# A change to a kernel

A Trainium2 kernel in raw Bass. Each change is traced through the code before it is run; then its result is given, and at the end why.

## The inputs

The reference program's inputs, by name, type and shape:

~~~text
x: float32 [384, 1024]
src: int32 [6528]
dst: int32 [6528]
edge_type_5: int32 [6528]
L0_gnn_edge_type_weights: float32 [4]
L0_gnn_wq: float32 [1024, 1024]
L0_gnn_bq: float32 [1024]
L0_gnn_wk: float32 [1024, 1024]
L0_gnn_bk: float32 [1024]
L0_gnn_wv: float32 [1024, 1024]
L0_gnn_bv: float32 [1024]
L0_gnn_wiq: float32 [1024, 1024]
L0_gnn_biq: float32 [1024]
L0_gnn_wik: float32 [1024, 1024]
L0_gnn_bik: float32 [1024]
L0_gnn_wiv: float32 [1024, 1024]
L0_gnn_biv: float32 [1024]
L0_gnn_wo: float32 [1024, 1024]
L0_gnn_bo: float32 [1024]
L0_ffn_clip_x: float32 [1]
L0_ffn_clip_down: float32 [1]
L0_ffn_w_gate: float32 [352, 1024]
L0_ffn_w_up: float32 [352, 1024]
L0_ffn_w_down: float32 [1024, 352]
~~~

## The kernel

This version passes the check below. Parts that the changes do not touch are left out, as marked.

~~~python
from contextlib import ExitStack
import concourse.bass as bass
from concourse import mybir
F32 = mybir.dt.float32
F32R = mybir.dt.float32r
BF16 = mybir.dt.bfloat16
F16 = mybir.dt.float16
I32 = mybir.dt.int32
ALU = mybir.AluOpType
ACT = mybir.ActivationFunctionType
X_AXIS = mybir.AxisListType.X
AXES = (X_AXIS, mybir.AxisListType.XY)
P = 128
N = 384
NT = N // P
C = 1024
KT = C // P
D = 64
HC = C // 2
E = 6528
EC = 56
GROUPS = 13
LISTS = 3
PER_LIST = E // P // LISTS
I_F = 352
I_TILES = [(0, P), (P, P), (2 * P, I_F - 2 * P)]
IT = len(I_TILES)
RING = 4
STAGE = 4
PIECES = [slice(q * C // 4, (q + 1) * C // 4) for q in range(4)]
CV, CIV, CQ, CK, CPAIR, CO = 0, 8, 16, 24, 32, 48
CHUNKS = 56
BACK = 30
AHEAD = 2
MAGIC = 1.5 * 2.0 ** 23
HALF = 1536.0
HALF_BITS = 0x6600
NO_EDGE = -1e30
QMAX = 127.0
LN_EPS = 1e-5
SCALE = 1.0 / D ** 0.5
BIAS_V, BIAS_Q, BIAS_K, BIAS_IQ, BIAS_IK, BIAS_IV = (KT * i for i in range(6))
def gnn_ffn(nc, x, weights, biases, bias_o, edge_cols, edge_rows, edge_w, clips,
            w_gate_up, w_down, codes, out):
    with ExitStack() as ctx:
        def sb(name, shape, dt):
            return ctx.enter_context(nc.sbuf_tensor(name, shape, dt))
        def sem(name):
            return ctx.enter_context(nc.semaphore(name))
        X = sb("X", [P, NT, C], F32)
        XT = [sb(f"XT{i}", [P, KT, N], F32R) for i in range(2)]
        AT = [sb(f"AT{i}", [P, KT, N], F32R) for i in range(2)]
        QT = [sb(f"QT{i}", [P, KT, N], F32R) for i in range(2)]
        V2 = sb("V2", [P, NT, C], F32)
        stage = sb("stage", [P, STAGE, C], F32)
        ring = [sb(f"ring{i}", [P, RING, C], F32R) for i in range(2)]
        scratch = sb("scratch", [P, 3 * NT * N], F32)
        PT = [[sb(f"PT{h}{i}", [P, NT, N], F32R) for i in range(2)] for h in range(2)]
        Q2 = [[sb(f"Q2{b}{i}", [P, N], F32R) for i in range(2)] for b in range(2)]
        K2 = [sb(f"K2{i}", [P, N], F32R) for i in range(2)]
        ROWS = [slice(h * D, h * D + D) for h in range(2)]
        VA = [sb(f"VA{h}", [P, NT, P], F32R) for h in range(2)]
        guT = sb("guT", [P, KT, 2 * I_F], BF16)
        wdT = sb("wdT", [P, IT, C], BF16)
        ident = sb("ident", [P, P], F32)
        wide = sb("wide", [P, 5 * P], BF16)
        tri = sb("tri", [P, P], BF16)
        place = sb("place", [P, EC], I32)
        last_stats = sb("last_stats", [P, 3, 6], F32)
        bounds = sb("bounds", [P, 4], F32)
        bias = sb("bias", [P, 6 * KT], F32)
        edges = sb("edges", [P, 3, EC], I32)
        erow = sb("erow", [2 * EC, P], I32)
        rows = sb("rows", [2 * EC, P], F16)
        sel = sb("sel", [2 * EC, EC], F16)
        later = sb("later", [P, 8, P], BF16)
        turner = sb("turner", [P, P], F16)
        minus = sb("minus", [P, 1], F32)
        fsc = sb("fsc", [P, 3, 2 * 4, 2], F32)
        ecol = sb("ecol", [P, 8, EC], F32)
# ... lines 81 to 94 left out
        PS = ctx.enter_context(nc.psum_tensor("PS", [P, 8, HC], F32))
        PROJ, TPOSE, OUT = 0, 2, 1
        def score_bank(p, h, m):
            return 2 + h * NT + m if p < 7 else 2 + (2 * m + h) % 4
        def turn_bank(p, h, m):
            return 2 + h * NT + m if p < 7 else 2 + (h * NT + m) % 4
        INNER_V = ((7, 6, 5), (0, 1, 4))
        KEYS = 4
        gu_in = [V2[:, 0:2, HC:C], scratch[:, 0:C].rearrange("p (b c) -> p b c", b=2), V2[:, 0:2, 0:HC]]
        dn_in = [V2[:, 2, HC:HC + I_F], scratch[:, C:C + I_F], V2[:, 2, 0:I_F]]
        gu_half = [a.bitcast(F16).rearrange("p b (c two) -> p b c two", two=2)[:, :, :, 0] for a in gu_in]
        dn_half = [a.bitcast(F16).rearrange("p (c two) -> p c two", two=2)[:, :, 0] for a in dn_in]
        FFN_BUF = (2, 0, 1, 2, 0, 1, 0, 1)
        FFN_LANDED = (32, 32, 32, 48, 64, 64, 96, 80)
        SM = [scratch[:, h * NT * N:(h + 1) * NT * N].rearrange("p (t n) -> p t n", t=NT) for h in range(2)]
        mask = scratch[:, 2 * NT * N:3 * NT * N].rearrange("p (t n) -> p t n", t=NT)
        bo_bc = scratch[:, C + I_F:2 * C + I_F]
        at = KT * N // 2
        xqT = scratch[:, 0:at].bitcast(BF16).rearrange("p (k n) -> p k n", k=KT)
        hq = scratch[:, at:at + IT * N // 2].bitcast(BF16).rearrange("p (i n) -> p i n", i=IT)
        at += IT * N // 2
        units = [area.rearrange("p (k n) -> p k n", k=4)
                 for area in [V2[:, u // 2, u % 2 * HC:(u % 2 + 1) * HC] for u in range(4)]
                 + [stage[:, 1, u * HC:(u + 1) * HC] for u in range(2)]]
        sig, hid = V2[:, :, 0:N], V2[:, :, HC:HC + N]
        down_t = [sig[:, j, :] for j in range(NT)] + [stage[:, 0:2, :].rearrange("p s c -> p (s c)")[:, j * N:(j + 1) * N]
                                                      for j in range(KT - NT)]
        blank = scratch[:, 3 * C:3 * C + N].rearrange("p (a n) -> p a n", a=1)
        gu_ps = PS[:, 2, :].bitcast(F16).rearrange("p (k i) -> p k i", k=KT)
        dn_ps = PS[:, 3, :].bitcast(F16)[:, 0:IT * P].rearrange("p (i o) -> p i o", i=IT)
        WO, GATE, UP, DOWN, RED = ((0, 6), (7, 4), (5, (2, 4))), (2, 5, 1), (0, 7, 3), ((6, 2, 5, 1), (4, 0, 7, 3)), (5, 4)
        TURNED = ((1, 0, 7), (3, 6, 4))
        V_BANK = (7, 6, 0, 1, 0, 1, 0, 1)
        FIRST = (4, 5, 6, 0, 1, 2, 3, 7)
        def x_turned(k):
            return PS[:, k, 0:N].rearrange("p (m n) -> p m n", m=NT) if k < 7 else PS[:, 4:4 + NT, N:HC]
        xt_tile = [[XT[i][:, k, :].rearrange("p (m n) -> p m n", m=NT) for k in range(KT)] for i in range(2)]
        def wo_chunk(c):
            if c < RING:
                return [ring[i][:, c, :] for i in range(2)]
            area, at_c = (QT, (c - RING) * C) if c < 7 else (AT, 0)
            return [area[i][:, :, :].rearrange("p k n -> p (k n)")[:, at_c:at_c + C] for i in range(2)]
        def turned(hf, m):
            return PS[:, TURNED[hf][m], :].rearrange("p (k n) -> p k n", k=4)
        stage_in = [sem(f"stage_in{i}") for i in range(STAGE)]
        w_high = sem("w_high")
# ... lines 141 to 163 left out
        codes_blank = [sem(f"codes_blank{b}") for b in range(LISTS)]
        place_ready = sem("place_ready")
        scattered = [sem(f"scattered{b}") for b in range(LISTS)]
        code_back = sem("code_back")
        pool_chain = sem("pool_chain")
        key_full = sem("key_full")
        key_used = sem("key_used")
        ffn_in = [sem(f"ffn_in{i}") for i in range(3)]
        iv_full = sem("iv_full")
        ffn_q = sem("ffn_q")
        ffn_full = sem("ffn_full")
        ffn_evac = sem("ffn_evac")
        s_full = [sem(f"s_full{h}") for h in range(2)]
        s_seen = sem("s_seen")
        s_free = sem("s_free")
        greatest_in = sem("greatest_in")
        exp_done = sem("exp_done")
        p_ready = sem("p_ready")
        vp_high = sem("vp_high")
        vp_seen = sem("vp_seen")
        vp_low = sem("vp_low")
        o_full = sem("o_full")
        o_high = sem("o_high")
        o_low = sem("o_low")
        soft_in = sem("soft_in")
# ... lines 189 to 199 left out
        gu_full = sem("gu_full")
        sig_ready = sem("sig_ready")
        h_scale = sem("h_scale")
        ht_ready = sem("ht_ready")
# ... lines 204 to 211 left out
            def __init__(self, eng, s):
                self.eng, self.sem, self.n = eng, s, 0
            def link(self, ins):
                ins.then_inc(self.sem, 1)
                self.n = self.n + 1
            def join(self):
                self.eng.wait_ge(self.sem, self.n)
            def step(self, ins):
                self.link(ins)
                self.join()
        block = ctx.enter_context(nc.Block())
        @block.sync
        def _(sp):
            def load(c, slot):
                sp.dma_start(stage[:, slot, :], weights[bass.ds(c, 1), :, :].rearrange("c p n -> p (c n)")
                             ).then_inc(stage_in[slot], 16)
            def load_ffn(s, turned):
                if turned:
                    sp.wait_ge(ffn_full, turned)
                i, j = s // 4, s % 4
                buf = FFN_BUF[s]
                if j < IT:
                    sp.dma_start(gu_in[buf], w_gate_up[IT * i + j:IT * i + j + 1, :, :].rearrange(
                        "s p (b n) -> p (s b) n", b=2)).then_inc(ffn_in[buf], 16)
                sp.dma_start(dn_in[buf], w_down[s:s + 1, :, :].rearrange("s p n -> p (s n)")
                             ).then_inc(ffn_in[buf], 16)
            for t in range(NT):
                sp.dma_start(X[:, t, :], x[t * P:(t + 1) * P, :]).then_inc(x_in[t], 16)
            for c in range(STAGE):
                load(c, c)
            sp.wait_ge(blank_ready, 1)
            for b in range(LISTS):
                sp.dma_start(codes[b].rearrange("(m p n) -> p m n", m=NT, p=P), blank.to_broadcast([P, NT, N])
                             ).then_inc(codes_blank[b], 16)
            def chunks(first, last):
                with sp.Fori(first // STAGE, last // STAGE) as i:
                    for j in range(STAGE):
                        sp.wait_ge(w_low, STAGE * i + (j - STAGE + 1))
                        load(STAGE * i + j, j)
            def next_chunk(c):
                sp.wait_ge(w_low, c - STAGE + 1)
                load(c, c % STAGE)
            sp.wait_ge(t_full, KT)
            load_ffn(0, 0)
            load_ffn(1, 0)
            next_chunk(4)
            load_ffn(2, 0)
            next_chunk(5)
            for c in range(6, 10):
                next_chunk(c)
            for c in range(10, 13):
                next_chunk(c)
            load_ffn(3, 1)
            next_chunk(13)
            load_ffn(4, 2)
            load_ffn(5, 3)
            next_chunk(14)
            next_chunk(15)
            load_ffn(6, 5)
            next_chunk(16)
            load_ffn(7, 6)
            for c in range(17, 20):
                next_chunk(c)
            chunks(20, CHUNKS)
            for q in range(KT // 2):
                cs = slice(2 * q * P, 2 * (q + 1) * P)
                sp.wait_ge(y_out, 2 * q + 2)
                sp.dma_start(out.rearrange("(m p) c -> p m c", p=P)[:, :, cs], X[:, :, cs]).then_inc(out_done, 16)
            sp.wait_ge(out_done, 16 * (KT // 2))
        @block.gpsimd
        def _(pool):
            pool.memset(ident[:, :], 0.0).then_inc(consts, 1)
            pool.memset(wide[:, :], 0.0).then_inc(consts, 1)
            pool.memset(tri[:, :], 1.0).then_inc(consts, 1)
            pool.memset(minus[:, :], -HALF).then_inc(consts, 1)
            for w in range(4):
                ins = pool.memset(kinds[:, w:w + 1], float(w))
            ins.then_inc(consts, 1)
            pool.wait_ge(consts, 5)
            pool.affine_select(out=ident[:, :], in_=ident[:, :], compare_op=ALU.not_equal, fill=1.0,
                               base=0, pattern=[[-1, P]], channel_multiplier=1).then_inc(consts, 1)
            pool.affine_select(out=wide[:, 2 * P:3 * P], in_=wide[:, 2 * P:3 * P], compare_op=ALU.not_equal,
                               fill=1.0, base=0, pattern=[[-1, P]], channel_multiplier=1).then_inc(consts, 1)
            pool.affine_select(out=tri[:, :], in_=tri[:, :], compare_op=ALU.is_ge,
                               fill=0.0, base=-1, pattern=[[1, P]], channel_multiplier=-1).then_inc(consts, 1)
            pool.memset(gmx[:, 4:4 + IT], 0.0)
            pool.memset(fsc[:, :, :, :], 1.0)
            pool.memset(turner[:, :], 0.0).then_inc(consts, 1)
            pool.memset(sel[:, :], 0.0).then_inc(consts, 1)
            pool.wait_ge(consts, 10)
# ... lines 302 to 309 left out
            SRC, DST, KEY, TYP, NEG, VAL = range(6)
# ... lines 311 to 325 left out
            def low(c, slot):
                pool.wait_ge(w_high, c + 1)
                for piece in PIECES:
                    ins = pool.tensor_tensor(ring[1][:, slot, piece], stage[:, slot % STAGE, piece],
                                             ring[0][:, slot, piece].bitcast(F32), ALU.subtract)
                ins.then_inc(w_low, 1)
# ... lines 332 to 335 left out
            for i in range(PER_LIST):
                for b in range(LISTS):
                    t = b * PER_LIST + i
                    if i:
                        pool.wait_ge(scattered[b], 16 * i)
                    else:
                        pool.wait_ge(codes_blank[b], 16)
                    pool.indirect_dma_start(codes[b].rearrange("(n a) -> n a", a=1),
                                            bass.IndirectOffsetOnAxis(ap=place[:, t:t + 1], axis=0),
                                            ecol[:, VAL, t:t + 1], None, bounds_check=N * N - 1, oob_is_err=False
                                            ).then_inc(scattered[b], 16)
            pool.wait_ge(bo_added, 2 * NT)
            pool.wait_ge(ffn_full, 8)
            for b, area in enumerate((SM[0], SM[1], mask)):
                pool.wait_ge(scattered[b], 16 * PER_LIST)
                pool.dma_start(area, codes[b].rearrange("(m p n) -> p m n", m=NT, p=P)).then_inc(code_back, 16)
            pool.wait_ge(w_low, BACK)
            for c in range(BACK, CPAIR + 4):
                low(c, c % RING)
            def spare_low(c):
                pool.wait_ge(w_high, c + 1)
                high, low_part = wo_chunk(c - CO)
                pool.tensor_tensor(low_part, stage[:, c % STAGE, :], high.bitcast(F32), ALU.subtract).then_inc(w_low, 1)
            def pair_v(u):
                for h, r in enumerate(ROWS):
                    if u:
                        pool.wait_ge(o_full, 2 * u + h - 1)
                    pool.tensor_copy(VA[h][:, :, r], V2[:, :, u * P + h * D:u * P + h * D + D]).then_inc(vp_high, 1)
                    pool.wait_ge(vp_high, 2 * u + h + 1)
                    pool.sem_inc(vp_seen, 1)
                    pool.tensor_tensor(VA[h][:, :, ROWS[1 - h]], V2[:, :, u * P + h * D:u * P + h * D + D],
                                       VA[h][:, :, r].bitcast(F32), ALU.subtract).then_inc(vp_low, 1)
# ... lines 368 to 382 left out
        def _(act):
            chain = Chain(act, act_chain)
            act.dma_start(edges[:, :, :], edge_cols).then_inc(edges_in, 16)
            act.dma_start(erow[:, :], edge_rows).then_inc(edges_in, 16)
            act.dma_start(bias[:, :], biases).then_inc(small_in, 16)
            act.dma_start(ew[:, 0, :], edge_w.rearrange("(a n) -> a n", a=1).to_broadcast([P, 4])
                          ).then_inc(small_in, 16)
# ... lines 390 to 393 left out
            def high(c2, c, slot):
                act.wait_ge(stage_in[slot % STAGE], 16 * (c2 + 1))
                act.wait_ge(w_used, c + 1)
                act.activation(ring[0][:, slot, :], stage[:, slot % STAGE, :], ACT.Copy).then_inc(w_high, 1)
            def spare_high(c):
                act.wait_ge(stage_in[c % STAGE], 16 * (c // STAGE + 1))
                act.wait_ge(w_used, RING + (CO if c == CHUNKS - 1 else CO - 1))
                act.activation(wo_chunk(c - CO)[0], stage[:, c % STAGE, :], ACT.Copy).then_inc(w_high, 1)
            def t_take(tau, bank, dst):
                act.wait_ge(t_full, tau + 1)
                act.activation(dst, PS[:, bank, 0:N], ACT.Copy).then_inc(t_high, 1)
            act.wait_ge(var_ready, 1)
            act.activation(rs[:, 1, 0:1], rs[:, 0, 0:1], ACT.Sqrt).then_inc(root_ready, 1)
            act.wait_ge(x_in[1], 16)
            chain.step(act.activation(V2[:, 1, :], X[:, 1, :], ACT.Identity, accum_out=sums[:, 0:1]))
            chain.step(act.activation(sums[:, 1:2], sums[:, 0:1], ACT.Copy, scale=-1.0 / C))
            act.activation(V2[:, 1, :], X[:, 1, :], ACT.Square, bias=sums[:, 1:2], accum_out=sums[:, 2:3]
                           ).then_inc(sums_in, 1)
            act.wait_ge(var_ready, 2)
# ... lines 413 to 415 left out
            act.dma_start(bo_bc, bias_o.rearrange("(a n) -> a n", a=1).to_broadcast([P, C])).then_inc(bc_in, 16)
            for n, k in enumerate(FIRST):
                act.wait_ge(t_full, min(n + 2, KT))
                if n == KT - 1:
                    act.wait_ge(t_low, 2 + NT)
                act.activation(xt_tile[0][k], x_turned(k), ACT.Copy).then_inc(t_high, 1)
            def early(dst, chunk0, bias0):
                with act.Fori(0, 2) as i:
                    for j in range(4):
                        high(i + ((chunk0 + AHEAD + j) // STAGE), 4 * i + (chunk0 + AHEAD + j), (j + AHEAD) % RING)
                        act.wait_ge(w_used, 4 * i + (RING + chunk0 + j + 1))
                        act.activation(dst[0][:, bass.ds(4 * i + j, 1), :].rearrange("p k n -> p (k n)"),
                                       PS[:, PROJ + j % 2, 0:N], ACT.Identity,
                                       bias=bias[:, bass.ds(4 * i + (bias0 + j), 1)]).then_inc(proj_high, 1)
            act.wait_ge(small_in, 3 * 16)
            def ffn_take(s):
                i, j = s // 4, s % 4
                act.wait_ge(ffn_full, s + 1)
                if j < IT:
                    i0, iw = I_TILES[j]
                    act.activation(guT[:, :, I_F * i + i0:I_F * i + i0 + iw], gu_ps[:, :, 0:iw], ACT.Identity,
                                   bias=minus[:, 0:1])
                cs, last = slice(s * P, (s + 1) * P), I_TILES[2][1]
                act.activation(wdT[:, 0:2, cs], dn_ps[:, 0:2, :], ACT.Identity, bias=minus[:, 0:1])
                act.activation(wdT[0:last, 2, cs], dn_ps[0:last, 2, :], ACT.Identity, bias=minus[0:last, 0:1]
                               ).then_inc(ffn_evac, 1)
            for s in range(8):
                high((s + AHEAD) // STAGE, s + AHEAD, (s + AHEAD) % RING)
                if s == 7:
                    ffn_take(0)
                act.wait_ge(w_used, RING + s + 1)
                act.activation(AT[0][:, s, :], PS[:, V_BANK[s], 0:N], ACT.Identity,
                               bias=bias[:, BIAS_V + s:BIAS_V + s + 1]).then_inc(proj_high, 1)
            for s in range(8):
                high((s + CIV + AHEAD) // STAGE, s + CIV + AHEAD, (s + AHEAD) % RING)
                if s < 7:
                    ffn_take(s + 1)
                if s % 4 == 3:
                    act.wait_ge(ffn_full, (4, 8)[s // 4])
                    for m in range(NT):
                        if m < NT - 1:
                            act.wait_ge(iv_full, 2 * (s // 4) + m + 1)
                        else:
                            act.wait_ge(w_used, RING + CIV + s + 1)
                        act.activation(V2[:, m, s // 4 * HC:(s // 4 + 1) * HC], PS[:, INNER_V[s // 4][m], :], ACT.Copy
                                       ).then_inc(acc_free, 1)
            chain.step(act.activation(ew[:, 1, :], ew[:, 0, :], ACT.Abs))
            chain.step(act.activation(ew[:, 2, :], ew[:, 1, :], ACT.Exp, scale=-1.0))
            act.activation(ew[:, 3, :], ew[:, 2, :], ACT.Ln, bias=1.0).then_inc(soft_in, 1)
            act.activation(clip[:, 1, :], clip[:, 0, :], ACT.Exp, scale=-1.0).then_inc(soft_in, 1)
            early(QT, CQ, BIAS_Q)
            early(AT, CK, BIAS_K)
            def q_high(t):
                act.wait_ge(w_used, 2 * t + (RING + CPAIR + 1))
                act.activation(Q2[t % 2][0][:, :], PS[:, PROJ, 0:N], ACT.Identity,
                               bias=bias[:, BIAS_IQ + t:BIAS_IQ + t + 1]).then_inc(proj_high, 1)
            def k_high(t):
                act.wait_ge(w_used, 2 * t + (RING + CPAIR + 2))
                act.activation(K2[0][:, :], PS[:, PROJ + (t < 2), 0:N], ACT.Identity,
                               bias=bias[:, BIAS_IK + t:BIAS_IK + t + 1]).then_inc(proj_high, 1)
            def exps(p, h):
                act.wait_ge(greatest_in, 2 * p + h + 1)
                for m in range(NT):
                    ins = act.activation(SM[h][:, m, :], SM[h][:, m, :], ACT.Exp, scale=-1.0,
                                         bias=smx[:, 0, h * NT + m:h * NT + m + 1],
                                         accum_out=smx[:, 2, h * NT + m:h * NT + m + 1])
                ins.then_inc(exp_done, 1)
            def o_take(u, h):
                r = slice(h * D, h * D + D)
                act.wait_ge(o_full, 2 * u + h + 1)
                act.activation(XT[0][r, u, :], PS[r, OUT, 0:N], ACT.Identity,
                               bias=bias[r, BIAS_IV + u:BIAS_IV + u + 1]).then_inc(o_high, 1)
            def probs_high(u, h):
                for m in range(NT):
                    t_take(6 * u + (KT + h * NT + m), turn_bank(u, h, m), PT[h][0][:, m, :])
            def pair_high(c):
                high(c // STAGE, c, c % RING)
# ... lines 493 to 541 left out
            for m in range(NT):
                act.wait_ge(var_ready, 2 + m + 1)
                act.activation(rs[:, 1, m:m + 1], rs[:, 0, m:m + 1], ACT.Sqrt).then_inc(root_ready, 1)
                if m < NT - 1:
                    act.activation(V2[:, m, :], X[:, m, :], ACT.Identity, bias=nmean[:, m:m + 1]).then_inc(centred, 1)
                    act.wait_ge(centred, m + 1)
                    act.wait_ge(red_t, m + 1)
                    act.activation(V2[:, m, :], V2[:, m, :], ACT.Copy, scale=rs[:, 2, m:m + 1]).then_inc(y_scaled, 1)
            chain.step(act.activation(rs[:, 4, :], kinds[:, 0:NT], ACT.Silu))
            act.wait_ge(x_scaled, 1)
            for hf in range(2):
                for m in range(NT):
                    act.wait_ge(yt_full, 2 * m + hf + 1)
                    act.activation(units[NT * hf + m], turned(hf, m), ACT.Copy, scale=gmx[:, 11:12]
                                   ).then_inc(t_ready, 1)
            act.wait_ge(scales_ready, 1)
            for i, (_, iw) in enumerate(I_TILES):
                act.wait_ge(gu_full, 2 * i + 1)
                act.activation(sig[0:iw, i, :], PS[0:iw, GATE[i], 0:N], ACT.Silu,
                               scale=wsc[0:iw, 0, i:i + 1]).then_inc(sig_ready, 1)
            act.wait_ge(h_scale, 1)
            for i, (_, iw) in enumerate(I_TILES[1:], 1):
                act.activation(hid[0:iw, i, :], hid[0:iw, i, :], ACT.Copy,
                               scale=gmx[0:iw, 12:13]).then_inc(ht_ready, 1)
            act.wait_ge(dsc_ready, 1)
            for j in range(KT):
                act.wait_ge(d_full, j + 1)
                act.activation(down_t[j], PS[:, DOWN[0][j % 4], 0:N], ACT.Copy, scale=dsc[:, j:j + 1]).then_inc(d_scaled, 1)
        @block.tensor
        def _(pe):
            pe.sem_inc(w_used, RING)
            pe.wait_ge(consts, 11)
            def keep_clock(n, columns=slice(0, N), bank=0):
                for _ in range(n):
                    pe.matmul(PS[:, bank, columns], wide[:, 0:P], wide[:, 0:columns.stop - columns.start],
                              start=True, stop=True)
            spare_columns = slice(N, HC)
            keep_clock(42, spare_columns, 7)
            for m in range(NT):
                pe.wait_ge(y_ready, m + 1)
# ... lines 582 to 587 left out
                if m == 0:
                    keep_clock(36, spare_columns, 7)
            def passes(outs, lhs, rhs, start, stop):
                for n, (a, b) in enumerate(((0, 0), (0, 1), (1, 0))):
                    ins = pe.matmul(outs, lhs[a], rhs[b], start=start and n == 0, stop=stop and n == 2,
                                    skip_group_check=True)
                return ins
            def begin(c, a):
                pe.wait_ge(w_low, c + 1)
                if a is not None:
                    pe.wait_ge(proj_low, a + 1)
            def part(slot, bank, src, ks):
                w = [ring[i][:, slot, :].rearrange("p (k o) -> p k o", k=KT) for i in range(2)]
                for k in ks:
                    ins = passes(PS[:, PROJ + bank, 0:N], [w[i][:, k, :] for i in range(2)],
                                 [src[i][:, k, :] for i in range(2)], k == 0, k == KT - 1)
                return ins
            def finish(ins):
                ins.then_inc(w_used, 1)
            def project(c, a, slot, src):
                begin(c, a)
                finish(part(slot, slot % 2, src, range(KT)))
            def ffn_turn(s):
                pe.wait_ge(ffn_q, s + 1)
                if s:
                    pe.wait_ge(ffn_evac, s)
                buf = FFN_BUF[s]
                if s % 4 < IT:
                    iw = I_TILES[s % 4][1]
                    for k in range(KT):
                        pe.transpose(gu_ps[:, k, 0:iw], gu_half[buf][0:iw, k // 4, k % 4 * P:(k % 4 + 1) * P],
                                     turner[0:iw, 0:iw])
                for t, (i0, iw) in enumerate(I_TILES):
                    ins = pe.transpose(dn_ps[0:iw, t, :], dn_half[buf][:, i0:i0 + iw], turner[:, :])
                ins.then_inc(ffn_full, 1)
            def keys(g):
                if g > 1:
                    pe.wait_ge(key_used, g - 1)
                for n in range(4):
                    e = 4 * g + n
                    ins = pe.matmul(PS[:, KEYS + g % 2, n * P:(n + 1) * P],
                                    sel[:, e:e + 1].to_broadcast([2 * EC, P]), rows[:, :], start=True, stop=True,
                                    skip_group_check=True)
                ins.then_inc(key_full, 1)
            def low_last(s):
                w = [ring[i][:, s, :].rearrange("p (k o) -> p k o", k=KT) for i in range(2)]
                outs = PS[:, V_BANK[s], 0:N]
                pe.wait_ge(w_high, s + 1)
                def rest(n):
                    k = FIRST[n]
                    if s == 0:
                        pe.wait_ge(t_low, 2 + n + 1)
                    pe.matmul(outs, w[0][:, k, :], XT[1][:, k, :], start=False, stop=False, skip_group_check=True)
                def low_weight(n):
                    k = FIRST[n]
                    return pe.matmul(outs, w[1][:, k, :], XT[0][:, k, :], start=False, stop=n == KT - 1,
                                     skip_group_check=True)
                for n, k in enumerate(FIRST):
                    if s == 0:
                        pe.wait_ge(t_high, n + 1)
# ... lines 648 to 700 left out
            def score(p, tiles):
                for m in tiles:
                    for n, (a, b) in enumerate(((0, 0), (0, 1), (1, 0))):
                        for h, r in enumerate(ROWS):
                            ins = pe.matmul(PS[:, score_bank(p, h, m), 0:N], Q2[p % 2][a][r, m * P:(m + 1) * P],
                                            K2[b][r, :], start=n == 0, stop=n == 2)
                            if n == 2:
                                ins.then_inc(s_full[h], 1)
            def turn_probs(u, h):
                pe.wait_ge(p_ready, 2 * u + h + 1)
                for m in range(NT):
                    if u == 7 and (h, m) > (1, 0):
                        pe.wait_ge(t_low, 2 + KT + 6 * u + m)
                    for n in range(NT):
                        ins = pe.transpose(PS[:, turn_bank(u, h, m), n * P:(n + 1) * P],
                                           SM[h][:, n, m * P:(m + 1) * P], ident[:, :])
                    ins.then_inc(t_full, 1)
            def weigh(u, h):
                pe.wait_ge(vp_low, 2 * u + h + 1)
                if u or h:
                    pe.wait_ge(o_low, 2 * u + h)
                pe.wait_ge(t_low, 2 + KT + 6 * u + NT * (h + 1))
                for m in range(NT):
                    for s in range(2):
                        ins = pe.matmul(PS[:, OUT, 0:N], VA[h][:, m, :], PT[h][s][:, m, :],
                                        start=(m, s) == (0, 0), stop=(m, s) == (NT - 1, 1))
                ins.then_inc(o_full, 1)
            def pair_part(c, ks, bank=0):
                return part(c % RING, bank, QT if c % 2 == 0 else AT, ks)
            def pair_project(c, bank=0):
                finish(pair_part(c, range(KT), bank))
# ... lines 732 to 758 left out
            def output(m, hf, js):
                for j in js:
                    w = [chunk[:, :].rearrange("p (k o) -> p k o", k=2) for chunk in wo_chunk(4 * hf + j)]
                    if m == 0 or (m, hf) == (1, 0):
                        pe.wait_ge(w_low, CO + 4 * hf + j + 1)
                        pe.wait_ge(o_low, 4 * (j + 1))
                    for k2 in range(2):
                        k = 2 * j + k2
                        ins = passes(PS[:, WO[m][hf], :], [XT[i][:, k, m * P:(m + 1) * P] for i in range(2)],
                                     [w[i][:, k2, :] for i in range(2)], k == 0, k == KT - 1)
                    if j == 3:
                        ins.then_inc(wo_full, 1)
# ... lines 771 to 802 left out
            def output_last(g):
                if g:
                    pe.wait_ge(x_added, 4)
                cs = slice(g * HC // 2, (g + 1) * HC // 2)
                for j in range(4):
                    w = [chunk[:, :].rearrange("p (k o) -> p k o", k=2) for chunk in wo_chunk(4 + j)]
                    for k2 in range(2):
                        k = 2 * j + k2
                        ins = passes(PS[:, WO[2][1][g], cs], [XT[i][:, k, 2 * P:3 * P] for i in range(2)],
                                     [w[i][:, k2, cs] for i in range(2)], k == 0, k == KT - 1)
                ins.then_inc(wo_full, 1)
            def turn_y(m, hf):
                pe.wait_ge(y_scaled, m + 1 if m < NT - 1 else NT + hf)
                for k in range(4):
                    kc = 4 * hf + k
                    ins = pe.transpose(turned(hf, m)[:, k, :], V2[:, m, kc * P:(kc + 1) * P], ident[:, :])
                ins.then_inc(yt_full, 1)
            def spread_max(n, at_col, turns):
                pe.wait_ge(red_t, turns)
                pe.transpose(PS[:, RED[n], 0:P], gmx[:, at_col:at_col + 1].to_broadcast([P, P]), ident[:, :]
                             ).then_inc(red_b, 1)
# ... lines 824 to 833 left out
            turn_y(2, 0)
            keep_clock(2, red_columns, WO[2][1][0])
            turn_y(2, 1)
            keep_clock(4, red_columns, WO[2][1][0])
            def gate_up(g, i):
                i0, iw = I_TILES[i]
                for k in range(4, KT):
                    ins = pe.matmul(PS[0:iw, (GATE, UP)[g][i], 0:N], guT[:, k, g * I_F + i0:g * I_F + i0 + iw],
                                    xqT[:, k, :], start=False, stop=(k == KT - 1), skip_group_check=True)
                ins.then_inc(gu_full, 1)
            for m in range(NT):
                ms = slice(m * P, (m + 1) * P)
                pe.wait_ge(xq_ready, m + 1)
                for g in range(2):
                    for i in range(IT):
                        if m == 0 and g == 1:
                            pe.wait_ge(t_ready, i + 2)
                        i0, iw = I_TILES[i]
                        for k in range(4):
                            pe.matmul(PS[0:iw, (GATE, UP)[g][i], ms], guT[:, k, g * I_F + i0:g * I_F + i0 + iw],
                                      xqT[:, k, ms], start=(m, k) == (0, 0), stop=False, skip_group_check=True)
            pe.wait_ge(xq_ready, 2 * NT)
            for i in range(IT):
                gate_up(0, i)
                gate_up(1, i)
            keep_clock(5, red_columns, RED[1])
            spread_max(1, 8, NT + 1)
            keep_clock(11, red_columns, DOWN[0][0])
            def down(j, parts):
                for i in parts:
                    iw = I_TILES[i][1]
                    if j == 0:
                        pe.wait_ge(hq_ready, i + 1)
                    ins = pe.matmul(PS[:, DOWN[0][j % 4], 0:N], wdT[0:iw, i, j * P:(j + 1) * P], hq[0:iw, i, :],
                                    start=(i == 0), stop=(i == IT - 1), skip_group_check=True)
                    if i == IT - 1:
                        ins.then_inc(d_full, 1)
            def turn_back(j):
                pe.wait_ge(d_scaled, j + 1)
                if j >= 4:
                    pe.wait_ge(y_out, j - 3)
                for m in range(NT):
                    ins = pe.transpose(PS[:, DOWN[1][j % 4], m * P:(m + 1) * P], down_t[j][:, m * P:(m + 1) * P], ident[:, :])
                ins.then_inc(back_full, 1)
            for i in range(2):
# ... lines 879 to 882 left out
            for j in range(4, KT):
                pe.wait_ge(d_scaled, j - 3)
                turn_back(j - 4)
                down(j, range(IT))
            turn_back(KT - 4)
            turn_back(KT - 3)
# ... lines 889 to 891 left out
        def _(dve):
# ... lines 893 to 895 left out
            def moments(m):
                dve.wait_ge(x_in[m], 16)
                for g in range(2):
                    chain.link(dve.bn_stats(stats[:, m, g, :], X[:, m, g * HC:(g + 1) * HC]))
                chain.join()
                chain.step(dve.bn_aggr(mv[:, m, :], stats[:, m, :, :].rearrange("p a b -> p (a b)")))
                return dve.tensor_scalar(rs[:, 0, m:m + 1], mv[:, m, 1:2], LN_EPS, 0.25, ALU.add, ALU.mult)
            def norm(m, cs=slice(0, C)):
                dve.tensor_scalar(V2[:, m, cs], X[:, m, cs], mv[:, m, 0:1], rs[:, 2, m:m + 1],
                                  ALU.subtract, ALU.mult).then_inc(y_ready, 1)
# ... lines 906 to 929 left out
            def t_rest(tau, bank, high, low):
                dve.wait_ge(t_high, tau + 1)
                dve.tensor_tensor(low, PS[:, bank, 0:N], high.bitcast(F32), ALU.subtract).then_inc(t_low, 1)
# ... lines 933 to 935 left out
            SRC, DST, KEY, TYP, NEG, VAL = range(6)
            def tile_low(a, k, b, dst, col):
                dve.wait_ge(proj_high, a + 1)
                at_k = [dst[s][:, bass.ds(k, 1), :].rearrange("p k n -> p (k n)") for s in range(2)]
                dve.scalar_tensor_tensor(at_k[1], PS[:, PROJ + b, 0:N], bias[:, bass.ds(col, 1)],
                                         at_k[0].bitcast(F32), ALU.add, ALU.subtract).then_inc(proj_low, 1)
            dve.wait_ge(small_in, 3 * 16)
            def once(g):
                if g > 1:
                    dve.wait_ge(key_used, g - 1)
                dve.wait_ge(key_full, g + 1)
                for n in range(4):
                    e = 4 * g + n
                    ins = dve.scalar_tensor_tensor(later[:, g % 2 * 4 + n, :], PS[:, KEYS + g % 2, n * P:(n + 1) * P],
                                                   ecol[:, KEY, e:e + 1], tri[:, :], ALU.is_equal, ALU.mult,
                                                   accum_out=dup[:, e:e + 1])
                ins.then_inc(key_used, 1)
            def ffn_step(s):
                buf, j = FFN_BUF[s], s % 4
                dve.wait_ge(ffn_in[buf], FFN_LANDED[s])
                if j < IT:
                    chain.link(dve.tensor_reduce(fsc[:, 0, s, 0:1], gu_in[buf], AXES[1], ALU.max,
# ... lines 958 to 965 left out
                dve.tensor_scalar(dn_in[buf], dn_in[buf], fsc[:, 2, s, 1:2], MAGIC + HALF_BITS, ALU.mult, ALU.add
                                  ).then_inc(ffn_q, 1)
            dve.wait_ge(consts, 11)
            dve.wait_ge(cols_ready, 1)
            def low(c):
                dve.wait_ge(w_high, c + 1)
                dve.tensor_tensor(ring[1][:, c % RING, :], stage[:, c % STAGE, :], ring[0][:, c % RING, :].bitcast(F32),
                                  ALU.subtract).then_inc(w_low, 1)
# ... lines 974 to 992 left out
            for s in range(8):
                low(CQ + 2 + s)
                if s < 2 * NT:
                    m, cs = s // 2, slice(s % 2 * HC, (s % 2 + 1) * HC)
                    dve.tensor_tensor(X[:, m, cs], X[:, m, cs], bo_bc[:, cs], ALU.add).then_inc(bo_added, 1)
                tile_low(s + 8, s, s % 2, QT, s + BIAS_Q)
            dve.wait_ge(soft_in, 2)
# ... lines 1000 to 1004 left out
            def k_tile(s):
                if CK + 2 + s < BACK:
                    low(CK + 2 + s)
                tile_low(s + 16, s, s % 2, AT, s + BIAS_K)
# ... lines 1009 to 1023 left out
            def weight_of(w):
                chain.step(dve.tensor_scalar(SM[1], kind, kinds[:, w:w + 1], ew[:, 5, w:w + 1], ALU.is_equal, ALU.mult))
                chain.step(dve.tensor_tensor(mask, mask, SM[1], ALU.add))
# ... lines 1027 to 1030 left out
            def q_low(t):
                dve.wait_ge(proj_high, 2 * t + 25)
                dve.scalar_tensor_tensor(Q2[t % 2][1][:, :], PS[:, PROJ, 0:N], bias[:, BIAS_IQ + t:BIAS_IQ + t + 1],
                                         Q2[t % 2][0][:, :].bitcast(F32), ALU.add, ALU.subtract).then_inc(proj_low, 1)
            def k_low(t):
                dve.wait_ge(proj_high, 2 * t + 26)
                dve.scalar_tensor_tensor(K2[1][:, :], PS[:, PROJ + (t < 2), 0:N], bias[:, BIAS_IK + t:BIAS_IK + t + 1],
                                         K2[0][:, :].bitcast(F32), ALU.add, ALU.subtract).then_inc(proj_low, 1)
            def masked(p, h, tiles):
                for m in tiles:
                    dve.wait_ge(s_full[h], NT * p + m + 1)
                    dve.sem_inc(s_seen, 1)
                    ins = dve.tensor_tensor_reduce(SM[h][:, m, :], PS[:, score_bank(p, h, m), 0:N], mask[:, m, :],
                                                   -SCALE, 3e38, ALU.add, ALU.min,
                                                   smx[:, 0, h * NT + m:h * NT + m + 1])
                    if (p, m) == (7, 0):
                        ins.then_inc(s_free, 1)
                    if m == NT - 1:
                        ins.then_inc(greatest_in, 1)
            def normalise(p, h):
                hs = slice(h * NT, (h + 1) * NT)
                dve.wait_ge(exp_done, 2 * p + h + 1)
                chain.step(dve.reciprocal(smx[:, 3, hs], smx[:, 2, hs]))
                for m in range(NT):
                    ins = dve.tensor_scalar(SM[h][:, m, :], SM[h][:, m, :], smx[:, 3, h * NT + m:h * NT + m + 1],
                                            None, ALU.mult)
                ins.then_inc(p_ready, 1)
            def o_rest(u, h):
                r = ROWS[h]
                dve.wait_ge(o_high, 2 * u + h + 1)
                chain.step(dve.scalar_tensor_tensor(XT[1][r, u, :], PS[r, OUT, 0:N], bias[r, BIAS_IV + u:BIAS_IV + u + 1],
                                                    XT[0][r, u, :].bitcast(F32), ALU.add, ALU.subtract))
                dve.tensor_tensor(XT[1][r, u, :], PS[ROWS[1 - h], OUT, 0:N], XT[1][r, u, :].bitcast(F32), ALU.add
                                  ).then_inc(o_low, 1)
            def probs_low(u, h):
                for m in range(NT):
                    t_rest(6 * u + (KT + h * NT + m), turn_bank(u, h, m), PT[h][0][:, m, :], PT[h][1][:, m, :])
# ... lines 1068 to 1103 left out
            def greatest(n):
                dve.wait_ge(red_b, n + 1)
                chain.step(dve.tensor_reduce(gmx[:, 9 + n:10 + n], PS[:, RED[n], 0:P], X_AXIS, ALU.max))
                return dve.reciprocal(gmx[:, 11 + n:12 + n], gmx[:, 9 + n:10 + n])
            most, least, over, under = (smx[:, c, :] for c in range(4))
            for m in range(NT):
# ... lines 1110 to 1117 left out
                for n, cs, acc in parts:
# ... lines 1119 to 1123 left out
                    dve.tensor_tensor_reduce(X[:, m, cs], acc, X[:, m, cs], 1.0, -3e38,
                                             ALU.add, ALU.max, to).then_inc(x_added, 1)
                    dve.wait_ge(x_added, t + 1)
                    chain.link(dve.bn_stats(last_stats[:, n, :] if m == NT - 1 else stats[:, m, n, :], X[:, m, cs]))
# ... lines 1128 to 1158 left out
                if m:
                    dve.wait_ge(red_t, m)
                    dve.scalar_tensor_tensor(gmx[:, m:m + 1], over[:, m:m + 1], inv, gmx[:, m - 1:m],
                                             ALU.mult, ALU.max).then_inc(red_t, 1)
                else:
                    dve.tensor_tensor(gmx[:, m:m + 1], over[:, m:m + 1], inv, ALU.mult).then_inc(red_t, 1)
            def last_y(hf):
                cs = slice(hf * HC, (hf + 1) * HC)
                dve.tensor_scalar(V2[:, NT - 1, cs], X[:, NT - 1, cs], mv[:, NT - 1, 0:1], rs[:, 2, NT - 1:NT],
                                  ALU.subtract, ALU.mult).then_inc(y_scaled, 1)
            dve.wait_ge(y_scaled, NT - 1)
# ... lines 1170 to 1174 left out
            def round_off(src, dst):
                chain.step(dve.tensor_scalar(src, src, QMAX, -QMAX - 1.0, ALU.min, ALU.max))
                return dve.tensor_scalar(dst, src, MAGIC, MAGIC, ALU.add, ALU.subtract)
            for hf in range(2):
                for m in range(NT):
                    u = NT * hf + m
                    dve.wait_ge(t_ready, u + 1)
                    round_off(units[u], xqT[:, 4 * hf:4 * hf + 4, m * P:(m + 1) * P]).then_inc(xq_ready, 1)
            for i, (_, iw) in enumerate(I_TILES):
                sg, ht = sig[0:iw, i, :], hid[0:iw, i, :]
                dve.wait_ge(sig_ready, i + 1)
                dve.wait_ge(gu_full, 2 * i + 2)
                chain.step(dve.scalar_tensor_tensor(ht, PS[0:iw, UP[i], 0:N], wsc[0:iw, 1, i:i + 1], sg,
                                                    ALU.mult, ALU.mult))
                chain.link(dve.tensor_reduce(gmx[0:iw, 4 + i:5 + i], ht, X_AXIS, ALU.max, apply_absolute_value=True))
                if i == 1:
                    chain.join()
                    chain.link(dve.tensor_scalar(gmx[:, 7:8], gmx[:, 4:5], gmx[:, 5:6], clip[:, 2, 1:2], ALU.max, ALU.mult))
            chain.join()
            dve.scalar_tensor_tensor(gmx[:, 8:9], gmx[:, 6:7], clip[:, 2, 1:2], gmx[:, 7:8], ALU.mult, ALU.max
                                     ).then_inc(red_t, 1)
            greatest(1).then_inc(h_scale, 1)
            dve.tensor_scalar(dsc[:, :], fsc[:, 1, :, 1], gmx[:, 10:11], None, ALU.mult).then_inc(dsc_ready, 1)
            dve.wait_ge(h_scale, 1)
            chain.step(dve.tensor_scalar(hid[:, 0, :], hid[:, 0, :], gmx[:, 12:13], QMAX, ALU.mult, ALU.min))
            chain.step(dve.tensor_scalar(hid[:, 0, :], hid[:, 0, :], -QMAX - 1.0, MAGIC, ALU.max, ALU.add))
            dve.tensor_scalar(hq[:, 0, :], hid[:, 0, :], MAGIC, None, ALU.subtract).then_inc(hq_ready, 1)
            for i, (_, iw) in enumerate(I_TILES[1:], 1):
                dve.wait_ge(ht_ready, i)
                round_off(hid[0:iw, i, :], hq[0:iw, i, :]).then_inc(hq_ready, 1)
            for j in range(KT):
                cs = slice(j * P, (j + 1) * P)
                dve.wait_ge(back_full, j + 1)
                dve.tensor_tensor(X[:, :, cs], PS[:, DOWN[1][j % 4], 0:N].rearrange("p (m n) -> p m n", m=NT), X[:, :, cs],
                                  ALU.add).then_inc(y_out, 1)
NAMES = ["x", "weights", "biases", "bias_o", "edge_cols", "edge_rows", "edge_w", "clips",
# ... lines 1211 to 1215 left out
    def tiles(w):
        return np.asarray(w).reshape(KT, P, KT, P).transpose(0, 3, 2, 1).reshape(KT, P, C)
    def halves(w):
        return np.asarray(w).reshape(2, HC, 4, 2, P).transpose(0, 2, 4, 3, 1).reshape(8, P, C)
# ... lines 1220 to 1238 left out
def kernel(**inputs):
# ... lines 1240 to 1244 left out
    args = [nc.dram_tensor(f"in_{n}", arrays[f"in_{n}"].shape, mybir.dt.from_np(arrays[f"in_{n}"].dtype),
                           kind="ExternalInput").ap() for n in NAMES]
    out = nc.dram_tensor("out", (N, C), F32, kind="ExternalOutput").ap()
    codes = [nc.dram_tensor(f"codes{b}", (N * N,), F32, kind="Internal").ap() for b in range(LISTS)]
# ... lines 1249 to 1252 left out
~~~

## The check

Each version is built for the chip and then run in the instruction-level simulator with its race detector on. The run must end, and the outputs must be finite and agree with the reference within bounds. A version can fail by a data race, a semaphore race, a deadlock, NaN or inf, wrong values, a read of memory that it has not written, or a refusal by the build. The simulator fills memory that was never written with NaN and refuses most reads of bytes that still belong to an earlier tile.

## Change 1, to the kernel above

~~~diff
--- before.py
+++ after.py
@@ -61,7 +61,7 @@
         ROWS = [slice(h * D, h * D + D) for h in range(2)]
         VA = [sb(f"VA{h}", [P, NT, P], F32R) for h in range(2)]
         guT = sb("guT", [P, KT, 2 * I_F], BF16)
-        wdT = sb("wdT", [P, IT, C], BF16)
+        wdN = sb("wdN", [P, KT, I_F], BF16)
         ident = sb("ident", [P, P], F32)
         wide = sb("wide", [P, 5 * P], BF16)
         tri = sb("tri", [P, P], BF16)
@@ -121,7 +121,10 @@
                                                       for j in range(KT - NT)]
         blank = scratch[:, 3 * C:3 * C + N].rearrange("p (a n) -> p a n", a=1)
         gu_ps = PS[:, 2, :].bitcast(F16).rearrange("p (k i) -> p k i", k=KT)
-        dn_ps = PS[:, 3, :].bitcast(F16)[:, 0:IT * P].rearrange("p (i o) -> p i o", i=IT)
+        DN_BANK = (6, 2, 0)
+        wdT = stage[:, 2:4, :].rearrange("p s c -> p (s c)").bitcast(BF16)[:, 0:IT * C].rearrange("p (i c) -> p i c", i=IT)
+        def dn_ps(i):
+            return PS[:, DN_BANK[i], :].bitcast(BF16)
         WO, GATE, UP, DOWN, RED = ((0, 6), (7, 4), (5, (2, 4))), (2, 5, 1), (0, 7, 3), ((6, 2, 5, 1), (4, 0, 7, 3)), (5, 4)
         TURNED = ((1, 0, 7), (3, 6, 4))
         V_BANK = (7, 6, 0, 1, 0, 1, 0, 1)
@@ -173,6 +176,10 @@
         ffn_q = sem("ffn_q")
         ffn_full = sem("ffn_full")
         ffn_evac = sem("ffn_evac")
+        down_packed = sem("down_packed")
+        down_full = sem("down_full")
+        down_ready = sem("down_ready")
+        up_seen = sem("up_seen")
         s_full = [sem(f"s_full{h}") for h in range(2)]
         s_seen = sem("s_seen")
         s_free = sem("s_free")
@@ -225,9 +232,9 @@
             def load(c, slot):
                 sp.dma_start(stage[:, slot, :], weights[bass.ds(c, 1), :, :].rearrange("c p n -> p (c n)")
                              ).then_inc(stage_in[slot], 16)
-            def load_ffn(s, turned):
-                if turned:
-                    sp.wait_ge(ffn_full, turned)
+            def load_ffn(s, taken):
+                if taken:
+                    sp.wait_ge(ffn_evac, taken)
                 i, j = s // 4, s % 4
                 buf = FFN_BUF[s]
                 if j < IT:
@@ -267,9 +274,9 @@
             load_ffn(5, 3)
             next_chunk(14)
             next_chunk(15)
-            load_ffn(6, 5)
+            load_ffn(6, 4)
             next_chunk(16)
-            load_ffn(7, 6)
+            load_ffn(7, 5)
             for c in range(17, 20):
                 next_chunk(c)
             chunks(20, CHUNKS)
@@ -345,7 +352,8 @@
                                             ecol[:, VAL, t:t + 1], None, bounds_check=N * N - 1, oob_is_err=False
                                             ).then_inc(scattered[b], 16)
             pool.wait_ge(bo_added, 2 * NT)
-            pool.wait_ge(ffn_full, 8)
+            pool.wait_ge(ffn_full, 6)
+            pool.wait_ge(down_packed, 8)
             for b, area in enumerate((SM[0], SM[1], mask)):
                 pool.wait_ge(scattered[b], 16 * PER_LIST)
                 pool.dma_start(area, codes[b].rearrange("(m p n) -> p m n", m=NT, p=P)).then_inc(code_back, 16)
@@ -430,15 +438,13 @@
             act.wait_ge(small_in, 3 * 16)
             def ffn_take(s):
                 i, j = s // 4, s % 4
-                act.wait_ge(ffn_full, s + 1)
+                act.wait_ge(ffn_q, s + 1)
+                act.activation(wdN[:, s, :], dn_half[FFN_BUF[s]], ACT.Identity, bias=minus[:, 0:1]).then_inc(down_packed, 1)
                 if j < IT:
                     i0, iw = I_TILES[j]
+                    act.wait_ge(ffn_full, IT * i + j + 1)
                     act.activation(guT[:, :, I_F * i + i0:I_F * i + i0 + iw], gu_ps[:, :, 0:iw], ACT.Identity,
-                                   bias=minus[:, 0:1])
-                cs, last = slice(s * P, (s + 1) * P), I_TILES[2][1]
-                act.activation(wdT[:, 0:2, cs], dn_ps[:, 0:2, :], ACT.Identity, bias=minus[:, 0:1])
-                act.activation(wdT[0:last, 2, cs], dn_ps[0:last, 2, :], ACT.Identity, bias=minus[0:last, 0:1]
-                               ).then_inc(ffn_evac, 1)
+                                   bias=minus[:, 0:1]).then_inc(ffn_evac, 1)
             for s in range(8):
                 high((s + AHEAD) // STAGE, s + AHEAD, (s + AHEAD) % RING)
                 if s == 7:
@@ -451,7 +457,8 @@
                 if s < 7:
                     ffn_take(s + 1)
                 if s % 4 == 3:
-                    act.wait_ge(ffn_full, (4, 8)[s // 4])
+                    act.wait_ge(ffn_full, (4, 6)[s // 4])
+                    act.wait_ge(down_packed, (5, 8)[s // 4])
                     for m in range(NT):
                         if m < NT - 1:
                             act.wait_ge(iv_full, 2 * (s // 4) + m + 1)
@@ -559,10 +566,17 @@
                 act.wait_ge(gu_full, 2 * i + 1)
                 act.activation(sig[0:iw, i, :], PS[0:iw, GATE[i], 0:N], ACT.Silu,
                                scale=wsc[0:iw, 0, i:i + 1]).then_inc(sig_ready, 1)
+            def down_take(i):
+                iw = I_TILES[i][1]
+                act.wait_ge(down_full, i + 1)
+                act.activation(wdT[0:iw, i, :], dn_ps(i)[0:iw, :], ACT.Copy).then_inc(down_ready, 1)
+            down_take(0)
+            down_take(1)
             act.wait_ge(h_scale, 1)
             for i, (_, iw) in enumerate(I_TILES[1:], 1):
                 act.activation(hid[0:iw, i, :], hid[0:iw, i, :], ACT.Copy,
                                scale=gmx[0:iw, 12:13]).then_inc(ht_ready, 1)
+            down_take(2)
             act.wait_ge(dsc_ready, 1)
             for j in range(KT):
                 act.wait_ge(d_full, j + 1)
@@ -608,17 +622,16 @@
                 begin(c, a)
                 finish(part(slot, slot % 2, src, range(KT)))
             def ffn_turn(s):
+                if s % 4 == IT:
+                    return
+                n = IT * (s // 4) + s % 4
                 pe.wait_ge(ffn_q, s + 1)
-                if s:
-                    pe.wait_ge(ffn_evac, s)
-                buf = FFN_BUF[s]
-                if s % 4 < IT:
-                    iw = I_TILES[s % 4][1]
-                    for k in range(KT):
-                        pe.transpose(gu_ps[:, k, 0:iw], gu_half[buf][0:iw, k // 4, k % 4 * P:(k % 4 + 1) * P],
-                                     turner[0:iw, 0:iw])
-                for t, (i0, iw) in enumerate(I_TILES):
-                    ins = pe.transpose(dn_ps[0:iw, t, :], dn_half[buf][:, i0:i0 + iw], turner[:, :])
+                if n:
+                    pe.wait_ge(ffn_evac, n)
+                buf, iw = FFN_BUF[s], I_TILES[s % 4][1]
+                for k in range(KT):
+                    ins = pe.transpose(gu_ps[:, k, 0:iw], gu_half[buf][0:iw, k // 4, k % 4 * P:(k % 4 + 1) * P],
+                                       turner[0:iw, 0:iw])
                 ins.then_inc(ffn_full, 1)
             def keys(g):
                 if g > 1:
@@ -856,13 +869,22 @@
             for i in range(IT):
                 gate_up(0, i)
                 gate_up(1, i)
-            keep_clock(5, red_columns, RED[1])
+            for i, (i0, iw) in enumerate(I_TILES):
+                if i == 1:
+                    pe.wait_ge(sig_ready, 1)
+                if i == 2:
+                    pe.wait_ge(up_seen, 1)
+                for s in range(KT):
+                    ins = pe.transpose(dn_ps(i)[0:iw, s * P:(s + 1) * P], wdN[:, s, i0:i0 + iw], wide[:, 2 * P:3 * P])
+                ins.then_inc(down_full, 1)
             spread_max(1, 8, NT + 1)
-            keep_clock(11, red_columns, DOWN[0][0])
+            pe.wait_ge(sig_ready, 2)
+            keep_clock(11, red_columns, GATE[1])
             def down(j, parts):
                 for i in parts:
                     iw = I_TILES[i][1]
                     if j == 0:
+                        pe.wait_ge(down_ready, i + 1)
                         pe.wait_ge(hq_ready, i + 1)
                     ins = pe.matmul(PS[:, DOWN[0][j % 4], 0:N], wdT[0:iw, i, j * P:(j + 1) * P], hq[0:iw, i, :],
                                     start=(i == 0), stop=(i == IT - 1), skip_group_check=True)
@@ -1186,6 +1208,7 @@
                 dve.wait_ge(gu_full, 2 * i + 2)
                 chain.step(dve.scalar_tensor_tensor(ht, PS[0:iw, UP[i], 0:N], wsc[0:iw, 1, i:i + 1], sg,
                                                     ALU.mult, ALU.mult))
+                dve.sem_inc(up_seen, 1)
                 chain.link(dve.tensor_reduce(gmx[0:iw, 4 + i:5 + i], ht, X_AXIS, ALU.max, apply_absolute_value=True))
                 if i == 1:
                     chain.join()
~~~

### Trace

1. Hunks in order.
- `wdT` [P,3,1024] BF16 (6144 bytes) becomes `wdN` [P,8,352] BF16 (5632 bytes).
- `DN_BANK = (6, 2, 0)`. `wdT` becomes a BF16 view of stage slots 2 and 3. `dn_ps(i)` is one whole bank in BF16.
- New semaphores: `down_packed`, `down_full`, `down_ready`, `up_seen`.
- `load_ffn` waits on `ffn_evac` instead of `ffn_full`. Its last two counts become 4 and 5.
- Pool waits `ffn_full` 6 and `down_packed` 8.
- `ffn_take` packs `wdN` untransposed. `ffn_evac` follows the gate/up copy only.
- The ACT V2 writes wait for `ffn_full` (4, 6) and `down_packed` (5, 8).
- ACT gains `down_take(0)`, `(1)` and later `(2)`.
- `ffn_turn` does only gate/up, six turns in all.
- PE transposes the down weights after `gate_up`. The idle matmuls move to `GATE[1]`, and `down` waits `down_ready`.
- DVE gains `up_seen`.

2. Are the new shapes and operands legal? A down transpose takes `wdN[:, s, i0:i0+iw]`, [128, iw] BF16, with `wide[:, 2P:3P]`, which Pool's `affine_select` makes a BF16 identity. The output is [iw, 128] BF16 at element s*128. Eight of them fill 1024 elements, which is 2048 bytes, one bank. The runs are even and aligned, as the Trainium skill's PSUM page asks of 2-byte transposes. The copy out is ACT reading PSUM and writing SBUF. SBUF use shrinks by 512 bytes. This closes.

3. Is `wdN` written before it is read? `ffn_take(0)` to `ffn_take(7)` write s = 0 to 7, each 352 wide, after `act.wait_ge(ffn_q, s + 1)`. Subtracting 1536 there instead of after the transpose leaves the same integer codes. PE reads much later, after `pe.wait_ge(xq_ready, 2 * NT)`, which depends on later ACT `t_ready` work. This closes.

4. Do the reloads overwrite live buffers? `FFN_BUF` is (2,0,1,2,0,1,0,1), and the gate/up turn count is n+1 for s = 0,1,2,4,5,6.
- s=3 replaces s=0: evac 1.
- s=4 replaces s=1: evac 2.
- s=5 replaces s=2: evac 3.
- s=6 replaces s=4, the fourth turn: evac 4.
- s=7 replaces s=5, the fifth turn: evac 5.

Each evac stands on the ACT instruction after the pack of the same s, and ScalarE is strict FIFO. The turn's PE reads lie behind `ffn_full`. The counts agree.

5. Are V2 and scratch released properly? Half 0 of V2 is buffer 2, used by s=0 and s=3. `down_packed` 5 covers s=0 to 4, and `ffn_full` 4 covers the turn of s=0. Half 1 is buffer 0, last used by s=6; `ffn_full` 6 and `down_packed` 8 cover it. Pool's mask load over buffer 1 needs s=5 turned and s=7 packed; 6 and 8 cover those.

6. Can the new waits form a cycle early on? ACT reaches `ffn_take(0)` at s=7 of the first loop. Takes 1 to 7 come at s=0 to 6 of the second.
- Load 6 needs take 4 (second loop s=3) and serves take 6 (s=5).
- Load 7 needs take 5 (s=4) and serves take 7 (s=6).
- Chunk 16 sits behind load 6 and is wanted by `high` at s=6. Chunk 17 sits behind load 7 and is wanted at s=7.

No cycle shows between SP and ACT. Where DVE calls `ffn_step` and PE calls `ffn_turn` is left out, so nothing more is claimed.

7. Is `wdT` in stage 2 and 3 free? The last loads there are chunks 54 and 55, consumed for the output projection before the feed-forward starts. `units` uses slot 1. `down_t` uses 5*384 = 1920 of 2048 words in slots 0 and 1. No overlap.

8. Who else holds the three PSUM banks when PE writes them?
- Bank 6 was `TURNED[1][1]`, read by ACT before `t_ready` 5, which the six `xq_ready` imply.
- Bank 2 is `GATE[0]`; `sig_ready` 1 follows ACT's read.
- Bank 0 is `UP[0]`; `up_seen` comes after `chain.step` has waited for DVE's read, so this sequencer increment is not early.
- Idle matmuls go to bank 5, `GATE[1]`, behind `sig_ready` 2.

The writes close.

9. Late order: ACT does three `sig`, takes 0 and 1, then waits `h_scale`. PE does transposes 0, 1, 2, then `spread_max`; DVE then makes `h_scale`. Take 2 follows the two `hid` copies. All waits can be met.

10. Are ACT's reads of those banks finished before `down` overwrites them? `DOWN[0] = (6, 2, 5, 1)`. Column j=0 writes bank 6, j=1 bank 2, j=2 bank 5, j=3 bank 1. The new wait is only under `if j == 0:`, as `pe.wait_ge(down_ready, i + 1)`.
- j=0, i=0: `down_ready` 1 means ACT has read bank 6. Closed.
- j=3: bank 1 was `GATE[2]`; its ACT read precedes take 0 on ACT. Closed.
- j=1, i=0: bank 2 holds `dn_ps(1)`, read by `down_take(1)`, whose completion is `down_ready` 2.

11. Which waits precede j=1, i=0? The lines under `for i in range(2):` are partly left out. The `i` there, the `parts` argument and the wait placed at j == 0 for each part indicate part-outer order: columns 0 to 3 for part 0, then part 1. In that order PE has passed only `down_ready` 1 and `hq_ready` 1 when it issues j=1 with `start` into bank 2.

12. Does `hq_ready` 1 imply `down_take(1)` indirectly? It comes from DVE on `hid[:, 0, :]`, after `h_scale`, from `greatest(1)`, from `red_b`, from PE's `spread_max`, from DVE's `red_t`. The latest ACT event in that chain is `sig_ready` 3, before either take. ACT's scaling of `hid` parts 1 and 2 does follow take 1, but only gates `hq_ready` 2 and 3. Nothing orders the bank 2 read with the matmul. The Trainium skill's PSUM page makes TensorE writing and ScalarE reading one bank and quadrant a collision, and it would also spoil the weights of part 1.

13. Remaining places: `turn_back(1)` writes bank 0, where `dn_ps(2)` was read; j=0, i=2 waits `down_ready` 3 before any turn back. This closes.

14. Weighing. The one open place is bank 2: `down(1, ...)` of part 0 against `down_take(1)`, guarded by count 1 where count 2 is needed. In time the DVE chain may usually outlast the copy, but no semaphore says so. The doubt is the left-out loop body: column-outer order would pass `down_ready` 3 first. The forecast is a data race in PSUM.

Verdict before the run: it fails with a data race (chance of passing: 32 in 100).

### Result

The version failed with a data race.

~~~text
PsumBankConflict: PSUM bank conflict (core 0): PE WRITE(PS) and the earlier Activation READ(PS) both use PSUM bank 2, partitions 0-31, and nothing orders them: the earlier instruction is Activation instruction #272 and engine PE is only synchronized with Activation instructions through #271.
Prior Instruction I-1378 : ACT Activation wait:S[down_full]>=2 out=[dt.bfloat16@stage_set+5120:[[8192, 128], [1, 1024]]] in=[dt.bfloat16@PS_set+2048:[[8192, 128], [1, 1024]], 0, 1, 0] func=ActivationFunctionType.Copy  update:S[down_ready]++1
Current Instruction I-3628 :  PE Matmult out=[dt.float32@PS_set+1024:[[4096, 128], [1, 384]]] in=[dt.bfloat16@scratch_set+3072:[[6912, 128], [1, 384]], dt.bfloat16@stage_set+4224:[[8192, 128], [1, 128]]] start_tensor_calc=True stop_tensor_calc=False tile_size=(128, 128) tile_position=(0, 0) 
~~~

## Trying a fix

Steps 10 to 12 found this fault. Instruction #272 is `down_take(1)`: `wait:S[down_full]>=2`, output `stage_set+5120`, part 1. The PE weights at `stage_set+4224` are column 1 of part 0, written to bank 2. PE is synchronized only through #271, so count 2 must precede column 1.

~~~diff
--- before.py
+++ after.py
@@ -885,5 +885,5 @@
                     iw = I_TILES[i][1]
                     if j == 0:
-                        pe.wait_ge(down_ready, i + 1)
+                        pe.wait_ge(down_ready, max(i + 1, 2))
                         pe.wait_ge(hq_ready, i + 1)
                     ins = pe.matmul(PS[:, DOWN[0][j % 4], 0:N], wdT[0:iw, i, j * P:(j + 1) * P], hq[0:iw, i, :],
~~~

Column 0 of part 0 now waits for both early copies, so the bank 2 read is complete before column 1 starts there. ACT makes both copies before it waits for `h_scale`, and PE has already issued their transposes, so no cycle forms. Part 2 still waits for 3, before bank 0 is reused. The remaining risk is a second fault that the race hid in the left-out loop or in the values. Chance of passing: 88 in 100.

The patched version passed the check.

The run confirms that count 2 before column 0 of part 0 closes the conflict in bank 2, and shows no second fault in the simulator; the patched version was not run on a chip. The patch cures the fault and keeps the whole change. It gives up one overlap: column 0, which writes bank 6, now also waits for the copy out of bank 2. A wait for count 2 before column 1 of part 0 alone would order the same pair and leave column 0 free; that form was not run.

## Why change 1 failed

The Trainium skill's PSUM page decides the case: a TensorE write and a ScalarE read of one bank and quadrant at once collide, and the read can return wrong data. Before the change, bank 2's last ACT reader ahead of `down` was the `sig` copy, and `hq_ready` 1 stood behind it. On a chip an overlap of the two could spoil part 1 of `wdT`. Not run on a chip.

The trace in hindsight. The right cause was reached; steps 10 to 12 decided it and hold. Step 1 is loose on one point: the five idle matmuls on `RED[1]` are dropped, and only the eleven move to `GATE[1]`. Step 11 inferred part-outer order from lines partly left out, and step 14 kept the doubt; the message's matmul, with PE synchronized only through #271, settles it. Step 6 left the call sites of `ffn_step` and `ffn_turn` open, and the passing run of the patched version shows no deadlock there. Step 13's bank 0 check holds, since `down` for part 2 waits for 3.

To carry over. When a change adds a new tenant to PSUM banks that a later loop writes in turn, check the wait for every bank that loop reaches before its next wait, not only for the bank of the column that carries the wait.
